# A change to a kernel

A Trainium2 kernel in raw Bass. Each change is traced through the code before it is run; then its result is given, and at the end why.

## The inputs

From the reference program:

~~~python
kernel_name = 'mk_adaln_d1_jaxref_r8_88c12a'
_drawn_inputs = setup_inputs
def setup_inputs(seed: int=0):
    np.random.seed(seed)
    _w = jnp.asarray
    def _L0_attn_setup():
        import math
        import jax, jax.numpy as jnp
        import numpy as np
        B, T, D = (2, 256, 256)
        NH, NKV = (32, 8)
        HD = D // NH
        key = jax.random.key(seed)
        kx, kq, kk, kv, ko = jax.random.split(key, 5)
        s = 1.0 / math.sqrt(D)
        return {'x': jax.random.normal(kx, (B, T, D), dtype=jnp.float32), 'wq': jax.random.normal(kq, (D, NH * HD), dtype=jnp.float32) * s, 'wk': jax.random.normal(kk, (D, NKV * HD), dtype=jnp.float32) * s, 'wv': jax.random.normal(kv, (D, NKV * HD), dtype=jnp.float32) * s, 'wo': jax.random.normal(ko, (NH * HD, D), dtype=jnp.float32) * s}
    _L0_attn_in = _L0_attn_setup()
    def _L0_ffn_setup():
        import jax, jax.numpy as jnp
        import numpy as np
        TOP_K = 4
        key = jax.random.key(seed)
        ks = jax.random.split(key, 8)
        B, S, D, E, H, HS = (2, 256, 256, 16, 128, 512)
        scaled = lambda k, shape, fan: jax.random.normal(k, shape, jnp.float32) * fan ** (-0.5)
        return {'x': jax.random.normal(ks[0], (B, S, D), jnp.float32), 'w_router': scaled(ks[1], (D, E), D), 'we1': scaled(ks[2], (E, D, H), D), 'we3': scaled(ks[3], (E, D, H), D), 'we2': scaled(ks[4], (E, H, D), H), 'ws1': scaled(ks[5], (D, HS), D), 'ws3': scaled(ks[6], (D, HS), D), 'ws2': scaled(ks[7], (HS, D), HS)}
    _L0_ffn_in = _L0_ffn_setup()
    _L0_c = _w((lambda *s: np.random.randn(*s).astype(np.float32) * 0.05)(2, 256))
    _L0_wmod = _w((lambda *s: np.random.randn(*s).astype(np.float32) * 0.05)(256, 6 * 256) * 256 ** (-0.5))
    _d = {'L0_attn_x': _L0_attn_in['x'], 'L0_attn_wq': _L0_attn_in['wq'], 'L0_attn_wk': _L0_attn_in['wk'], 'L0_attn_wv': _L0_attn_in['wv'], 'L0_attn_wo': _L0_attn_in['wo'], 'L0_ffn_w_router': _L0_ffn_in['w_router'], 'L0_ffn_we1': _L0_ffn_in['we1'], 'L0_ffn_we3': _L0_ffn_in['we3'], 'L0_ffn_we2': _L0_ffn_in['we2'], 'L0_ffn_ws1': _L0_ffn_in['ws1'], 'L0_ffn_ws3': _L0_ffn_in['ws3'], 'L0_ffn_ws2': _L0_ffn_in['ws2'], 'L0_c': _L0_c, 'L0_wmod': _L0_wmod}
    _x0 = _d['L0_attn_x']
    _d['L0_attn_x'] = jax.random.normal(jax.random.fold_in(jax.random.key(seed), 1), (2, 1024, 256), dtype=_x0.dtype)
    del _x0
    return _d
def setup_inputs(seed=0):
    import zlib
    import numpy as np
    out = dict(_drawn_inputs(seed))
    spreads = {}
    factors = {}
    for name, (base, spread) in spreads.items():
        noise = np.random.default_rng([zlib.crc32(name.encode()), seed]).standard_normal(out[name].shape)
        drawn = base * np.exp(spread * noise) if base else spread * noise
        out[name] = jnp.asarray(drawn.astype(out[name].dtype))
    for name, factor in factors.items():
        out[name] = (out[name] * factor).astype(out[name].dtype)
    return out
~~~

## The kernel

This version passes the check below. Parts that the changes do not touch are left out, as marked.

~~~python
from contextlib import ExitStack
import concourse.bass as bass
from concourse import mybir
F32 = mybir.dt.float32
F32R = mybir.dt.float32r
BF16 = mybir.dt.bfloat16
U32 = mybir.dt.uint32
ALU = mybir.AluOpType
ACT = mybir.ActivationFunctionType
AX = mybir.AxisListType
P = 128
B, T, D = 2, 1024, 256
NH, NKV, HD = 32, 8, 8
REP = NH // NKV
DC = D // P
TT = 512
TJ = TT // P
NT = B * T // P
GROUPS = B * NKV
TC = T // P
E, H, HS, TOPK = 16, 128, 512, 4
NE = E + HS // H
NEARLY = 4
NLATE = NE - NEARLY
WCOLS = DC * 2 * H + D
W13 = DC * 2 * H
EPS = 1e-5
SCALE = HD ** -0.5
LEAST = -3.0e38
MASKED = -1.0e30
PROD = 4 * HD
STACK = PROD + 2
STEPS = [(0, c, c * P) for c in range(TC // 2)] + [(1, c, max(0, c - TC // 2) * P) for c in range(TC)]
NSTEP = len(STEPS)
def max_units():
    units = []
    for i in range(TC):
        n, key, part = i + 1, 0, 0
        while n >= 4:
            units += [(i, h, 1, key, 4 * P, part) for h in range(REP)]
            n, key, part = n - 4, key + 4 * P, part + 1
        if n >= 2:
            units += [(i, h, 2, key, 2 * P, part) for h in (0, 2)]
            n, key, part = n - 2, key + 2 * P, part + 1
        if n:
            units += [(i, 0, 4, key, P, part)]
    return units
UNITS = max_units()
NU = len(UNITS)
PARTS = 1 + max(u[5] for u in UNITS)
NB = 3
PER_STEP = NU // NSTEP
AHEAD = 2 * PER_STEP
LAG = 2
assert NU % NB == 0 and NU % NSTEP == 0 and NSTEP % (LAG + 1) == 0 and PER_STEP == 3
class Chain:
    def __init__(self, eng, sem, start):
        self.eng, self.sem, self.count, self.start = eng, sem, 0, start
    def link(self, ins):
        self.count += 1
        ins.then_inc(self.sem, 1)
        self.eng.wait_ge(self.sem, self.start + self.count)
def block_kernel(nc, x_in, wq_in, wk_in, wv_in, wo_in, wr_in, we1_in, we3_in, we2_in,
                 ws1_in, ws3_in, ws2_in, c_in, wmod_in, out):
    q_dram = nc.dram_tensor("q_parts", (2, GROUPS * REP * HD, T), F32, kind="Internal").ap()
    k_dram = nc.dram_tensor("k_parts", (2, GROUPS * HD, T), F32, kind="Internal").ap()
    y_dram = nc.dram_tensor("y_sums", (GROUPS, P, T), F32, kind="Internal").ap()
    r_dram = nc.dram_tensor("row_reciprocals", (B, NH, T), F32, kind="Internal").ap()
    x_view = x_in.rearrange("b (n p) d -> p (b n) d", p=P)
    out_view = out.rearrange("b (n p) d -> p (b n) d", p=P)
    whole = ExitStack()
    with whole:
        def sb(stack, name, shape, dt):
            return stack.enter_context(nc.sbuf_tensor(name, shape, dt))
        def sem(name):
            return whole.enter_context(nc.semaphore(name))
        psum = whole.enter_context(nc.psum_tensor("psum", [P, 8, 512], F32))
        bank = [psum[:, i, :] for i in range(8)]
        x_sb = sb(whole, "x_sb", [P, NT, D], F32)
        w_hi = sb(whole, "w_hi", [P, NEARLY, WCOLS], F32R)
        w_lo = sb(whole, "w_lo", [P, NEARLY, WCOLS], F32R)
        gate = sb(whole, "gate", [P, 2, B, D], F32)
        modc = sb(whole, "modc", [P, B, 2, DC, 2], F32)
        ident = sb(whole, "ident", [P, P], F32)
        ident_b = sb(whole, "ident_b", [P, P], BF16)
        wo_sb = sb(whole, "wo_sb", [P, DC, D], F32)
        wr_sb = sb(whole, "wr_sb", [P, DC, E], F32)
        stats = sb(whole, "stats", [P, NT, 6], F32)
        mv = sb(whole, "mv", [P, NT, 2], F32)
        sd = sb(whole, "sd", [P, NT], F32)
        rstd = sb(whole, "rstd", [P, NT], F32)
        def settled(eng):
            eng.sem_inc(passed, 1)
        passed = sem("passed")
        def moments(dve, link, tile):
            settled(dve)
            for j in range(TJ):
                ins = dve.bn_stats(stats[:, tile + j, :], x_sb[:, tile + j, :])
            link(ins)
        def deviations(dve, link, sqrt_ready, sqrt_done):
            settled(dve)
            for j in range(NT):
                ins = dve.bn_aggr(mv[:, j, :], stats[:, j, :])
            link(ins)
            dve.tensor_scalar(sd[:, :], mv[:, :, 1], EPS, None, ALU.add).then_inc(sqrt_ready, 1)
            dve.wait_ge(sqrt_done, 1)
            link(dve.reciprocal(rstd[:, :], sd[:, :]))
        def normalise(dve, tile, xn):
            for j in range(TJ):
                ins = dve.tensor_scalar(xn[:, j, :], x_sb[:, tile + j, :], mv[:, tile + j, 0:1],
                                        rstd[:, bass.ds(tile + j, 1)], ALU.subtract, ALU.mult)
            return ins
        attn = ExitStack()
        qa, qb = [[sb(attn, f"{n}{k}", [P, REP, T], F32R) for k in range(2)] for n in ("qa", "qb")]
        ka, kb = [[sb(attn, f"{n}{k}", [P, T], F32R) for k in range(2)] for n in ("ka", "kb")]
        v_all = sb(attn, "v_all", [P, GROUPS, TC, HD], F32)
        pro = ExitStack()
        wq_sb = sb(pro, "wq_sb", [P, DC, NH * HD], F32)
        wk_sb = sb(pro, "wk_sb", [P, DC, NKV * HD], F32)
        wv_sb = sb(pro, "wv_sb", [P, DC, NKV * HD], F32)
        wmod_sb = sb(pro, "wmod_sb", [P, DC, 6 * D], F32)
        c_sb = sb(pro, "c_sb", [P, DC, B], F32)
        c_rep = sb(pro, "c_rep", [P, DC, B, P], F32)
        g_sign = sb(pro, "g_sign", [P, 2, B, D], F32)
        g_size = sb(pro, "g_size", [P, 2, B, D], F32)
        xn = sb(pro, "xn", [P, 2, TJ, D], F32)
        h_t = sb(pro, "h_t", [P, 2, DC, TT], F32)
        k_parts = sb(pro, "k_parts_sb", [NKV * HD, 2, 2, TT], F32)
        q_parts = [w[:].rearrange("p e n -> p (e n)")[:, 0:2 * DC * TT].rearrange("p (a m t) -> p a m t", a=2, m=DC)
                   for w in (w_hi, w_lo)]
        c_in_s, wmod_s, wqkv_s = sem("c_loaded"), sem("wmod_loaded"), sem("wqkv_loaded")
        x_s = [sem(f"x_loaded_{k}") for k in range(2 * B)]
        consts_s, c_silu, c_repd = sem("consts_ready"), sem("c_silu"), sem("c_repeated")
        modc_mm, gate_mm, mod_done = sem("modc_mm"), sem("gate_mm"), sem("mod_done")
        d1 = sem("dve_chain1")
        var1, sqrt1, xn1 = sem("var1_ready"), sem("sqrt1_done"), sem("xn1_ready")
        xt_full, ht_ready = sem("xt_full"), sem("ht_ready")
        q_full, k_full, v_full = sem("q_full"), sem("k_full"), sem("v_full")
        hi_done, lo_done, v_done = sem("qk_high_done"), sem("qk_low_done"), sem("v_done")
        qk_out = [sem(f"qk_out_{k}") for k in range(2)]
        OUTS1 = 16 * (2 * DC + 2)
        zeros_s = sem("stacks_zeroed")
        MODCOLS = [1, 0, 4, 3]
        QKV = DC + 1
        with nc.Block() as block:
            @block.sync
            def _(sp):
                sp.dma_start(c_sb[:, :, 0], c_in[0, :].rearrange("(c p) -> p c", p=P),
                             allow_slow_non_contiguous=True).then_inc(c_in_s, 16)
                sp.dma_start(c_sb[:, :, 1], c_in[1, :].rearrange("(c p) -> p c", p=P),
                             allow_slow_non_contiguous=True).then_inc(c_in_s, 16)
                for q in range(4):
                    sp.dma_start(x_sb[:, q * TJ:(q + 1) * TJ, :], x_view[:, q * TJ:(q + 1) * TJ, :]).then_inc(x_s[q], 16)
                sp.dma_start(wq_sb[:], wq_in.rearrange("(c p) n -> p c n", p=P)).then_inc(wqkv_s, 16)
                sp.dma_start(wk_sb[:], wk_in.rearrange("(c p) n -> p c n", p=P)).then_inc(wqkv_s, 16)
                sp.dma_start(wv_sb[:], wv_in.rearrange("(c p) n -> p c n", p=P)).then_inc(wqkv_s, 16)
                sp.dma_start(wo_sb[:], wo_in.rearrange("(c p) n -> p c n", p=P)).then_inc(wqkv_s, 16)
# ... lines 158 to 174 left out
            def _(pool):
                pool.dma_start(wmod_sb[:], wmod_in.rearrange("(c p) n -> p c n", p=P)).then_inc(wmod_s, 16)
                pool.memset(ident[:], 0.0).then_inc(consts_s, 1)
                pool.memset(ident_b[:], 0.0).then_inc(consts_s, 1)
                pool.wait_ge(consts_s, 2)
                for m in (ident, ident_b):
                    pool.affine_select(out=m[:, :], in_=m[:, :], compare_op=ALU.not_equal, fill=1.0, base=0,
                                       pattern=[[-1, P]], channel_multiplier=1).then_inc(consts_s, 1)
                for tile in ka + kb + qa + qb:
                    pool.memset(tile[:].bitcast(F32), 0.0).then_inc(zeros_s, 1)
# ... lines 185 to 251 left out
                last.then_inc(gate_mm, 1)
            @block.vector
            def _(dve):
                dve.sem_inc(v_done, 1)
                dve.sem_inc(lo_done, QKV)
                chain = Chain(dve, d1, 0)
                for q in range(2 * B):
                    dve.wait_ge(x_s[q], 16)
                    moments(dve, chain.link, q * TJ)
                dve.wait_ge(c_silu, 1)
                dve.tensor_copy(c_rep[:], c_sb[:].unsqueeze(3).to_broadcast([P, DC, B, P])).then_inc(c_repd, 1)
                deviations(dve, chain.link, var1, sqrt1)
                dve.wait_ge(modc_mm, 1)
                for norm in range(2):
                    cols = bank[5][:, 8 * norm:8 * norm + 8].rearrange("p (k c b) -> p b c k", k=2, c=DC)
                    ins = dve.tensor_copy(modc[:, :, norm, :, :], cols)
                chain.link(ins)
                dve.tensor_scalar(modc[:, :, :, :, 0], modc[:, :, :, :, 0], 1.0, None, ALU.add).then_inc(mod_done, 1)
                dve.wait_ge(mod_done, 1)
                with dve.Fori(0, B) as b:
                    for half in range(2):
                        normalise(dve, b * TC + half * TJ, xn[:, half]).then_inc(xn1, 1)
                    for half in range(2):
                        n = 2 * b + half + 1
                        for c in range(DC):
                            dve.wait_ge(xt_full, DC * (n - 1) + c + 1)
                            dve.tensor_scalar(h_t[:, half, c, :], bank[6 * half + c][:], modc[:, b, 0, c, 0:1],
                                              modc[:, b, 0, c, 1:2], ALU.mult, ALU.add).then_inc(ht_ready, 1)
                    for half in range(2):
                        n = 2 * b + half + 1
                        for m in range(DC):
                            dve.wait_ge(hi_done, QKV * (n - 1) + m + 1)
                            dve.tensor_tensor(out=q_parts[half][:, 1, m, :], in0=bank[2 + m][:],
                                              in1=q_parts[half][:, 0, m, :].bitcast(F32), op=ALU.subtract).then_inc(lo_done, 1)
                        dve.wait_ge(hi_done, QKV * n)
                        dve.tensor_tensor(out=k_parts[:, half, 1, :].bitcast(F32R), in0=bank[4][0:NKV * HD, :],
                                          in1=k_parts[:, half, 0, :], op=ALU.subtract).then_inc(lo_done, 1)
                        dve.wait_ge(v_full, n)
                        dve.tensor_copy(v_all[:, bass.ds(b * NKV, NKV), half * TJ:(half + 1) * TJ, :]
                                        .rearrange("p g j d -> p j g d"),
                                        bank[5][:, 0:TJ * NKV * HD].rearrange("p (j g d) -> p j g d", j=TJ, g=NKV))\
                           .then_inc(v_done, 1)
                dve.wait_ge(gate_mm, 1)
                rows = psum[:, 6:8, :].rearrange("p g (b d) -> p g b d", b=B)
                dve.tensor_scalar(g_sign[:], rows, 0.0, 2.0, ALU.is_ge, ALU.mult)
                chain.link(dve.tensor_scalar(g_size[:], rows, -1.0, 0.25, ALU.mult, ALU.max))
                chain.link(dve.tensor_tensor(out=g_size[:], in0=g_size[:], in1=rows, op=ALU.max))
                for g in range(2):
                    ins = dve.scalar_tensor_tensor(out=gate[:, g, :, :], in0=g_sign[:, g, :, :], scalar=-1.0,
                                                   in1=g_size[:, g, :, :], op0=ALU.add, op1=ALU.mult)
                chain.link(ins)
                dve.tensor_scalar(gate[:, 1, :, :], gate[:, 1, :, :], 1.0 / (TOPK + 1), None, ALU.mult)
        pro.close()
        core = ExitStack()
        probs = sb(core, "probs", [P, LAG + 1, REP, TT], F32)
        v_aug = sb(core, "v_aug", [P, 2, TC, 32], F32)
        y_sb = sb(core, "y_sb", [P, 2, TT], F32)
        max_parts = sb(core, "max_parts", [P, REP, TC, PARTS], F32)
        neg_max = sb(core, "neg_max", [P, 2, REP * TC], F32)
        neg_max_f = sb(core, "neg_max_f", [P, REP * TC], F32)
        neg_max_t = sb(core, "neg_max_t", [2 * REP * TC, P], F32)
        w_raw = sb(core, "w_raw", [P, 2, WCOLS], F32)
        causal = sb(core, "causal", [P, P], BF16)
        ident4 = sb(core, "ident4", [P, REP, P], BF16)
        unit_bank, sum_bank = (4, 5, 6), 7
        qa_in, qb_in, raw_in = [[sem(f"{n}_{k}") for k in range(2)] for n in ("qa_loaded", "qb_loaded", "raw_loaded")]
        row_in, y_out = [[sem(f"{n}_{k}") for k in range(2)] for n in ("max_rows_loaded", "sums_out")]
        consts2, v_aug_s, parts_set = sem("consts2_ready"), sem("v_aug_ready"), sem("max_parts_set")
        unit_full, unit_free = sem("unit_full"), sem("unit_free")
        negm_done, negt_full, negt_done = sem("neg_max_done"), sem("neg_max_t_full"), sem("neg_max_t_done")
        st_full, p_full, p_masked, pv_done = sem("scores_full"), sem("probs_full"), sem("probs_masked"), sem("pv_done")
        y_done, hi2, lo2, d2 = sem("sums_copied"), sem("w_high_done"), sem("w_low_done"), sem("dve_chain2")
        LOADS = 16 * 8
        NDIAG = TC
        def wait_if(eng, s, value):
            if not isinstance(value, int) or value > 0:
                eng.wait_ge(s, value)
        def load_stacks(sp, group, q_tile, k_tile, par, loaded):
            for block8 in range(4):
                row = HD * block8
                q_rows = q_dram[block8 % 2, bass.ds(group * REP * HD, REP * HD), :]
                sp.dma_start(q_tile[par][row:row + HD].bitcast(F32), q_rows.rearrange("(h d) t -> d h t", h=REP))\
                  .then_inc(loaded[par], 16)
                sp.dma_start(k_tile[par][row:row + HD, :].bitcast(F32), k_dram[block8 // 2, bass.ds(group * HD, HD), :])\
                  .then_inc(loaded[par], 16)
        def load_expert(eng, raw, w1, w3, w2, loaded):
            cols = raw[:, 0:W13].rearrange("p (c w h) -> p c w h", c=DC, w=2)
            eng.dma_start(cols[:, :, 0, :], w1.rearrange("(c p) h -> p c h", p=P)).then_inc(loaded, 16)
            eng.dma_start(cols[:, :, 1, :], w3.rearrange("(c p) h -> p c h", p=P)).then_inc(loaded, 16)
            eng.dma_start(raw[:, W13:WCOLS], w2).then_inc(loaded, 16)
        def periods(eng, period):
            period(0, 0)
            period(0, 1)
            with eng.Fori(1, NEARLY // 2) as it:
                period(it, 0)
                period(it, 1)
            with eng.Fori(NEARLY // 2, GROUPS // 2 - 1) as it:
                period(it, 0, weights=False)
                period(it, 1, weights=False)
            period(GROUPS // 2 - 1, 0, last=1)
            period(GROUPS // 2 - 1, 1, last=2)
        def ahead(it, par, s, last):
            for u in range(PER_STEP * s + AHEAD, PER_STEP * (s + 1) + AHEAD):
                if u < NU and last < 2:
                    yield (it + par, 1 - par, u)
                elif u >= NU and last < 1:
                    yield (it + 1, par, u - NU)
        with nc.Block() as block:
            @block.sync
            def _(sp):
                def rows_in(it, par):
                    sp.wait_ge(negt_done, 2 * it + par + 1)
                    for part in range(2):
                        row = PROD + part
                        sp.dma_start(qb[par][row:row + 1].bitcast(F32),
                                     neg_max_t[part * REP * TC:(part + 1) * REP * TC, :]).then_inc(row_in[par], 16)
                def sums_out(group, half):
                    sp.wait_ge(y_done, 2 * group + half + 1)
                    sp.dma_start(y_dram[group, :, half * TT:(half + 1) * TT], y_sb[:, half, :]).then_inc(y_out[half], 16)
                def period(it, par, last=0, weights=True):
                    group = 2 * it + par
                    if last < 2:
                        wait_if(sp, st_full, 2 * NSTEP * group)
                        load_stacks(sp, group + 1, qb, kb, 1 - par, qb_in)
                    if last < 1:
                        sp.wait_ge(unit_full, NU * (group + 1))
                        load_stacks(sp, group + 2, qa, ka, par, qa_in)
                    if weights and last < 1:
                        wait_if(sp, lo2, group - 1)
                        load_expert(sp, w_raw[:, par, :], we1_in[group], we3_in[group], we2_in[group], raw_in[par])
                    if not (isinstance(group, int) and group == 0):
                        sums_out(group - 1, 1)
                    sums_out(group, 0)
                    if last < 2:
                        rows_in(it + par, 1 - par)
                load_stacks(sp, 0, qa, ka, 0, qa_in)
                load_stacks(sp, 0, qb, kb, 0, qb_in)
                load_stacks(sp, 1, qa, ka, 1, qa_in)
                rows_in(0, 0)
                periods(sp, period)
                sums_out(GROUPS - 1, 1)
                for k in range(2):
                    sp.wait_ge(y_out[k], 16 * GROUPS)
            @block.gpsimd
            def _(pool):
                pool.memset(causal[:], 0.0).then_inc(consts2, 1)
                pool.memset(ident4[:], 0.0).then_inc(consts2, 1)
                pool.memset(v_aug[:], 1.0).then_inc(consts2, 1)
                pool.wait_ge(consts2, 3)
                pool.affine_select(out=causal[:, :], in_=causal[:, :], compare_op=ALU.is_ge, fill=MASKED, base=0,
                                   pattern=[[1, P]], channel_multiplier=-1).then_inc(consts2, 1)
                pool.affine_select(out=ident4[:], in_=ident4[:], compare_op=ALU.not_equal, fill=1.0, base=0,
                                   pattern=[[0, REP], [-1, P]], channel_multiplier=1).then_inc(consts2, 1)
                def values(group, par):
                    pool.tensor_copy(v_aug[:, par, :, 0:HD], v_all[:, group, :, :]).then_inc(v_aug_s, 1)
                def period(it, par, last=0, weights=True):
                    group = 2 * it + par
                    for s, (half, c, off) in enumerate(STEPS):
                        if c >= half * (TC // 2):
                            pool.wait_ge(p_full, 2 * NSTEP * group + 2 * s + 2)
                            tile = probs[:, s % (LAG + 1), :, off:off + P]
                            settled(pool)
                            pool.affine_select(out=tile, in_=tile, compare_op=ALU.is_ge, fill=0.0, base=0,
                                               pattern=[[0, REP], [1, P]], channel_multiplier=-1).then_inc(p_masked, 1)
                        if s == 3 and last < 2:
                            wait_if(pool, pv_done, NSTEP * group)
                            values(group + 1, 1 - par)
                        if s == 4 and weights and last < 1:
                            pool.wait_ge(hi2, group + 1)
                            pool.tensor_tensor(out=w_lo[:, group, :], in0=w_raw[:, par, :],
                                               in1=w_hi[:, group, :].bitcast(F32), op=ALU.subtract).then_inc(lo2, 1)
                values(0, 0)
                periods(pool, period)
            @block.scalar
            def _(act):
                def turned(it, par):
                    group = 2 * it + par
                    act.wait_ge(negt_full, group + 1)
                    wait_if(act, row_in[1 - par], 32 * (it + par))
                    act.activation(neg_max_t[:], bank[unit_bank[0]][0:2 * REP * TC, 0:P], ACT.Copy).then_inc(negt_done, 1)
                def sums(group, half):
                    act.wait_ge(pv_done, NSTEP * group + (TC // 2, NSTEP)[half])
                    wait_if(act, y_out[half], 16 * group)
                    act.activation(y_sb[:, half, :], bank[sum_bank][:, :], ACT.Copy).then_inc(y_done, 1)
                def period(it, par, last=0, weights=True):
                    group = 2 * it + par
                    for s, (half, c, off) in enumerate(STEPS):
                        wait_if(act, pv_done, NSTEP * group + s - LAG)
                        for pair in range(2):
                            act.wait_ge(st_full, 2 * NSTEP * group + 2 * s + pair + 1)
                            act.activation(probs[:, s % (LAG + 1), 2 * pair:2 * pair + 2, off:TT],
                                           psum[:, 2 * pair:2 * pair + 2, off:TT], ACT.Exp, scale=SCALE).then_inc(p_full, 1)
                        if s == 1 and not (isinstance(group, int) and group == 0):
                            sums(group - 1, 1)
                        if s == 5:
                            sums(group, 0)
                        if s == 3 and weights and last < 1:
                            act.wait_ge(raw_in[par], 48 * (it + 1))
                            act.activation(w_hi[:, group, :], w_raw[:, par, :], ACT.Copy).then_inc(hi2, 1)
                        if s == NSTEP - 2 and last < 2:
                            turned(it + par, 1 - par)
                turned(0, 0)
                periods(act, period)
                sums(GROUPS - 1, 1)
            @block.tensor
            def _(pe):
                def unit(it, par, u):
                    i, h0, nh, key, w, _ = UNITS[u]
                    group, bk = 2 * it + par, bank[unit_bank[u % NB]]
                    if u == 0:
                        pe.wait_ge(qa_in[par], LOADS * (it + 1))
                    wait_if(pe, unit_free, NU * group + u - NB + 1)
                    if u == NB:
                        wait_if(pe, negt_done, group)
                    diag = key + w == (i + 1) * P
                    for k in range(nh):
                        last = pe.matmul(bk[:, k * w:(k + 1) * w], qa[par][:, h0 + k, i * P:(i + 1) * P],
                                         ka[par][:, key:key + w], start=(k == 0),
                                         stop=(k == nh - 1 and not diag), skip_group_check=True)
                    if diag:
                        last = pe.matmul(bk[:, 0:nh * w].rearrange("p (k w) -> p k w", k=nh)[:, :, w - P:w],
                                         causal[:], ident4[:, 0:nh, :], start=False, stop=True, skip_group_check=True)
                    last.then_inc(unit_full, 1)
                def turn(it, par, followed):
                    group = 2 * it + par
                    pe.wait_ge(negm_done, group + 1)
                    pe.wait_ge(unit_free, NU * (group + 1) + followed)
                    settled(pe)
                    pe.transpose(bank[unit_bank[0]][0:2 * REP * TC, 0:P],
                                 neg_max[:].rearrange("p a n -> p (a n)"), ident[:]).then_inc(negt_full, 1)
                def scores(it, par, s, pair):
                    half, c, off = STEPS[s]
                    group = 2 * it + par
                    if s == 0 and pair == 0:
                        pe.wait_ge(qb_in[par], LOADS * (it + 1))
                        pe.wait_ge(row_in[par], 32 * (it + 1))
                    wait_if(pe, p_full, 2 * NSTEP * group + 2 * s + pair - 1)
                    for h in (2 * pair, 2 * pair + 1):
                        last = pe.matmul(bank[h][:, off:TT], kb[par][:, c * P:(c + 1) * P],
                                         qb[par][:, h, half * TT + off:(half + 1) * TT],
                                         start=True, stop=True)
                    last.then_inc(st_full, 1)
                def product(it, par, s):
                    half, c, off = STEPS[s]
                    group = 2 * it + par
                    if s == 0:
                        pe.wait_ge(v_aug_s, group + 1)
                    if c == 0:
                        wait_if(pe, y_done, 2 * group + half)
                    pe.wait_ge(p_full, 2 * NSTEP * group + 2 * s + 2)
                    if c >= half * (TC // 2):
                        pe.wait_ge(p_masked, NDIAG * group + c + 1)
                    for h in range(REP):
                        last = pe.matmul(bank[sum_bank][32 * h:32 * h + 32, off:TT], v_aug[:, par, c, :],
                                         probs[:, s % (LAG + 1), h, off:TT], start=(c == 0),
                                         stop=(c == (TC // 2, TC)[half] - 1), skip_group_check=True)
                    last.then_inc(pv_done, 1)
                def period(it, par, last=0, weights=True):
                    for s in range(NSTEP):
                        units = list(ahead(it, par, s, last))
                        if s == NSTEP - 1 and last < 2:
                            turn(it + par, 1 - par, followed=1 if last == 0 else 0)
                        for k in range(PER_STEP):
                            if k < 2:
                                scores(it, par, s, k)
                            elif s >= LAG:
                                product(it, par, s - LAG)
                            elif par == 1:
                                product(it, 0, s - LAG + NSTEP)
                            elif not isinstance(it, int) or it > 0:
                                product(it - 1, 1, s - LAG + NSTEP)
                            if k < len(units):
                                unit(*units[k])
                pe.wait_ge(consts2, 5)
                pe.wait_ge(parts_set, 3)
                for u in range(NU):
                    unit(0, 0, u)
                for u in range(AHEAD):
                    if u == NB:
                        turn(0, 0, followed=1)
                    unit(0, 1, u)
                periods(pe, period)
                for s in range(NSTEP - LAG, NSTEP):
                    product(GROUPS // 2 - 1, 1, s)
            @block.vector
            def _(dve):
                def unit(it, par, u):
                    i, h0, nh, key, w, part = UNITS[u]
                    group = 2 * it + par
                    dve.wait_ge(unit_full, NU * group + u + 1)
                    dve.tensor_reduce(out=max_parts[:, h0:h0 + nh, i, part],
                                      in_=bank[unit_bank[u % NB]][:, 0:nh * w].rearrange("p (k w) -> p k w", k=nh),
                                      axis=AX.X, op=ALU.max).then_inc(unit_free, 1)
                    if u == NU - 1:
                        dve.wait_ge(unit_free, NU * (group + 1))
                        wait_if(dve, negm_done, group)
                        chain = Chain(dve, d2, 2 * group)
                        chain.link(dve.tensor_reduce(out=neg_max_f[:], in_=max_parts[:].rearrange("p h i a -> p (h i) a"),
                                                     axis=AX.X, op=ALU.max, negate=True))
                        wait_if(dve, negt_full, group)
                        chain.link(dve.tensor_copy(neg_max[:, 0, :].bitcast(F32R), neg_max_f[:]))
                        dve.tensor_tensor(out=neg_max[:, 1, :].bitcast(F32R), in0=neg_max_f[:], in1=neg_max[:, 0, :],
                                          op=ALU.subtract).then_inc(negm_done, 1)
                def period(it, par, last=0, weights=True):
                    for s in range(NSTEP):
                        for at in ahead(it, par, s, last):
                            unit(*at)
                dve.memset(max_parts[:], LEAST).then_inc(parts_set, 1)
                for par in range(2):
                    dve.memset(kb[par][PROD:STACK, :].bitcast(F32), 1.0).then_inc(parts_set, 1)
                dve.wait_ge(parts_set, 3)
                for u in range(NU):
                    unit(0, 0, u)
                for u in range(AHEAD):
                    unit(0, 1, u)
                periods(dve, period)
        core.close()
        attn.close()
        moe = ExitStack()
        h2_hi = sb(moe, "h2_hi", [P, DC, B * T], F32R)
        h2_lo = sb(moe, "h2_lo", [P, DC, B * T], F32R)
        CWR = 3 * E
        cw_t = sb(moe, "cw_t", [CWR, B * T], BF16)
        sel = sb(moe, "sel", [CWR, E, P], BF16)
        post = ExitStack()
        l_sb = sb(post, "l_sb", [P, B, T // 4], F32)
        y_t = sb(post, "y_t", [P, 2, DC, TT], F32)
        r_t = sb(post, "r_t", [P, 2, DC, TT], F32)
        att = sb(post, "att", [P, TJ, D], F32)
        xn2 = sb(post, "xn2", [P, 2, TJ, D], F32)
        h2 = sb(post, "h2", [P, 2, DC, TT], F32)
        iota16 = sb(post, "iota16", [P, E], F32)
        lg = sb(post, "lg", [P, NT, E], F32)
        lmax = sb(post, "lmax", [P, NT], F32)
        top = sb(post, "top", [P, NT, 8], F32)
        top_i = sb(post, "top_i", [P, NT, 8], U32)
        top_f = sb(post, "top_f", [P, NT, 8], F32)
        hit = sb(post, "hit", [P, NT, TOPK, E], F32)
        cw = sb(post, "cw", [P, NT, E], F32)
        cw_rest = sb(post, "cw_rest", [P, NT, E], F32)
        wsum = sb(post, "wsum", [P, NT], F32)
        cw_parts = sb(post, "cw_parts", [P, NT, 3, E], BF16)
        l_recip, r_out = sem("l_reciprocal"), sem("r_out")
        l_in = [sem(f"l_loaded_{b}") for b in range(B)]
        y_in = [sem(f"y_loaded_{k}") for k in range(2)]
        yn_done, att_full, att_done = sem("yn_done"), sem("att_full"), sem("att_gated")
        var2, sqrt2, xn2_done = sem("var2_ready"), sem("sqrt2_done"), sem("xn2_done")
        xt2_full, h2_done, h2_hi_s, h2_lo_s = sem("xt2_full"), sem("h2_done"), sem("h2_high_done"), sem("h2_low_done")
        lg_full, lg_ready, lg_exp, cwp_done = sem("logits_full"), sem("logits_ready"), sem("logits_exp"), sem("cw_parts_done")
        cwt_full, consts3, d3 = sem("cw_t_full"), sem("consts3_ready"), sem("dve_chain3")
        NLINK3 = 2
        lg_bank, cwt_bank = 4, (5, 6)
        with nc.Block() as block:
            @block.sync
            def _(sp):
                for b in range(B):
                    rows = y_dram[b * NKV:(b + 1) * NKV].rearrange("g (h r) (q t) -> g h r q t", r=32, q=4)
                    sp.dma_start(l_sb[:, b, :], rows[:, :, HD, :, :]).then_inc(l_in[b], 16)
                for b in range(B):
                    sp.wait_ge(l_recip, b + 1)
                    sp.dma_start(r_dram[b].rearrange("n (q t) -> (n q) t", q=4), l_sb[:, b, :]).then_inc(r_out, 16)
                sp.wait_ge(r_out, 16 * B)
                with sp.Fori(0, B) as b:
                    for half in range(2):
                        toks = slice(half * TT, (half + 1) * TT)
                        sp.wait_ge(att_full, 2 * b + half + 1)
                        for m in range(DC):
                            src = r_dram[b, 16 * m:16 * m + 16, toks].unsqueeze(1).to_broadcast([16, HD, TT])
                            sp.dma_start(r_t[:, half, m, :], src).then_inc(y_in[half], 16)
                            src = y_dram[bass.ds(b * NKV + 4 * m, 4), :, toks].rearrange("g (h r) t -> g h r t", r=32)
                            sp.dma_start(y_t[:, half, m, :], src[:, :, 0:HD, :]).then_inc(y_in[half], 16)
            @block.gpsimd
            def _(pool):
                pool.iota(iota16[:], pattern=[[1, E]], base=0, channel_multiplier=0,
                          allow_small_or_imprecise_dtypes=True).then_inc(consts3, 1)
# ... lines 627 to 697 left out
            def _(dve):
# ... lines 699 to 703 left out
                with dve.Fori(0, B) as b:
                    for half in range(2):
# ... lines 706 to 715 left out
                        moments(dve, chain.link, tile)
                        assert chain.count == NLINK3
                chain = Chain(dve, d3, NLINK3 * 2 * B)
                link = chain.link
# ... lines 720 to 773 left out
        def weights(e):
            return (w_hi[:, e, :], w_lo[:, e, :]) if e < NEARLY else (wl_hi[:, e - NEARLY, :], wl_lo[:, e - NEARLY, :])
        with nc.Block() as block:
            @block.sync
            def _(sp):
                for k in range(NLATE):
# ... lines 780 to 782 left out
                    if e < E:
                        load_expert(sp, wl_raw[:, k % 2, :], we1_in[e], we3_in[e], we2_in[e], wl_in[k % 2])
                    else:
                        cols = slice((e - E) * H, (e - E + 1) * H)
                        load_expert(sp, wl_raw[:, k % 2, :], ws1_in[:, cols], ws3_in[:, cols], ws2_in[cols, :], wl_in[k % 2])
# ... lines 788 to 792 left out
            def _(pool):
                for k in range(NLATE):
                    pool.wait_ge(wl_in[k % 2], 48 * (k // 2 + 1))
                    pool.tensor_copy(wl_hi[:, k, :], wl_raw[:, k % 2, :]).then_inc(wl_hi_s, 1)
                    pool.wait_ge(wl_hi_s, k + 1)
                    pool.tensor_tensor(out=wl_lo[:, k, :], in0=wl_raw[:, k % 2, :], in1=wl_hi[:, k, :].bitcast(F32),
                                       op=ALU.subtract).then_inc(wl_lo_s, 1)
            @block.scalar
            def _(act):
                with act.Fori(0, B * T // TT) as t:
                    def high(e):
                        if e < E:
                            act.wait_ge(cw_used, E * t + e + 1 + 2)
                        else:
                            act.wait_ge(mult_done, NE * t + e + 1 + 2)
                        act.wait_ge(down_done, NE * t + e - 1 + 2)
                        act.activation(g_hi[:, e % 2, :], mid[:, e % 2, :], ACT.Copy).then_inc(ghi_done, 1)
# ... lines 810 to 819 left out
            def _(pe):
                pe.sem_inc(down_done, 2)
                with pe.Fori(0, B * T // TT) as t:
                    at = t * TT
                    def up(e):
                        hi, lo = weights(e)
# ... lines 826 to 829 left out
                        for m in range(2):
                            n = 0
                            for w, h in ((hi, h2_hi), (lo, h2_hi), (hi, h2_lo)):
                                for c in range(DC):
                                    col = c * 2 * H + m * H
                                    last = pe.matmul(bank[2 * m + e % 2][:], w[:, col:col + H], h[:, c, bass.ds(at, TT)],
                                                     start=(n == 0), stop=(n == 5))
                                    n += 1
                        last.then_inc(up_full, 1)
                        if e < E:
                            pe.wait_ge(cw_used, E * t + e - 1 + 2)
                            settled(pe)
                            pe.matmul(bank[4 + e % 2][:], sel[:, e, :], cw_t[:, bass.ds(at, TT)], start=True, stop=True)\
                              .then_inc(cw_full, 1)
                    def down(e):
                        hi, lo = weights(e)
                        pe.wait_ge(glo_done, NE * t + e + 1 + 2)
                        if e == 0:
                            pe.wait_ge(y_read, t + 1)
                        for g, w in ((g_hi, hi), (g_lo, hi), (g_hi, lo)):
                            for j in range(TJ):
                                first = e == 0 and g is g_hi and w is hi and j % 2 == 0
                                last = pe.matmul(bank[6 + j // 2][:, (j % 2) * D:(j % 2 + 1) * D],
                                                 g[:, e % 2, j * P:(j + 1) * P], w[:, W13:WCOLS],
                                                 start=first, stop=(e == NE - 1 and w is lo), skip_group_check=True)
                        last.then_inc(down_done, 1)
                    for e in range(NE):
# ... lines 857 to 867 left out
                    def low(e):
                        dve.wait_ge(ghi_done, NE * t + e + 1)
                        dve.tensor_tensor(out=g_lo[:, e % 2, :], in0=mid[:, e % 2, :], in1=g_hi[:, e % 2, :].bitcast(F32),
                                          op=ALU.subtract).then_inc(glo_done, 1)
# ... lines 872 to 892 left out
_INS = ["L0_attn_x", "L0_attn_wq", "L0_attn_wk", "L0_attn_wv", "L0_attn_wo", "L0_ffn_w_router", "L0_ffn_we1",
        "L0_ffn_we3", "L0_ffn_we2", "L0_ffn_ws1", "L0_ffn_ws3", "L0_ffn_ws2", "L0_c", "L0_wmod"]
def kernel(**inputs):
# ... lines 896 to 901 left out
    for name in _INS:
        a = _np.ascontiguousarray(inputs[name])
        arrays[f"in_{name}_dram"] = a
        args.append(nc.dram_tensor(f"in_{name}_dram", a.shape, _mybir.dt.from_np(a.dtype), kind="ExternalInput").ap())
    args.append(nc.dram_tensor("out_0_dram", (B, T, D), _mybir.dt.float32, kind="ExternalOutput").ap())
# ... lines 907 to 910 left out
~~~

## The check

Each version is built for the chip and then run in the instruction-level simulator with its race detector on. The run must end, and the outputs must be finite and agree with the reference within bounds. A version can fail by a data race, a semaphore race, a deadlock, NaN or inf, wrong values, a read of memory that it has not written, or a refusal by the build. The simulator fills memory that was never written with NaN and refuses most reads of bytes that still belong to an earlier tile.

## Change 1, to the kernel above

~~~diff
--- before.py
+++ after.py
@@ -49,10 +49,11 @@
 NU = len(UNITS)
 PARTS = 1 + max(u[5] for u in UNITS)
 NB = 3
-PER_STEP = NU // NSTEP
-AHEAD = 2 * PER_STEP
+WITH = [4, 3, 2, 1, 4, 4, 4, 4, 4, 3, 2, 1]
+AHEAD = sum(WITH[9:])
+TURN = 10
 LAG = 2
-assert NU % NB == 0 and NU % NSTEP == 0 and NSTEP % (LAG + 1) == 0 and PER_STEP == 3
+assert sum(WITH) == NU and NU % NB == 0 and NSTEP % (LAG + 1) == 0
 class Chain:
     def __init__(self, eng, sem, start):
         self.eng, self.sem, self.count, self.start = eng, sem, 0, start
@@ -351,7 +352,7 @@
             period(GROUPS // 2 - 1, 0, last=1)
             period(GROUPS // 2 - 1, 1, last=2)
         def ahead(it, par, s, last):
-            for u in range(PER_STEP * s + AHEAD, PER_STEP * (s + 1) + AHEAD):
+            for u in range(sum(WITH[:s]) + AHEAD, sum(WITH[:s + 1]) + AHEAD):
                 if u < NU and last < 2:
                     yield (it + par, 1 - par, u)
                 elif u >= NU and last < 1:
@@ -448,7 +449,7 @@
                         if s == 3 and weights and last < 1:
                             act.wait_ge(raw_in[par], 48 * (it + 1))
                             act.activation(w_hi[:, group, :], w_raw[:, par, :], ACT.Copy).then_inc(hi2, 1)
-                        if s == NSTEP - 2 and last < 2:
+                        if s == 10 and last < 2:
                             turned(it + par, 1 - par)
                 turned(0, 0)
                 periods(act, period)
@@ -506,22 +507,30 @@
                                          probs[:, s % (LAG + 1), h, off:TT], start=(c == 0),
                                          stop=(c == (TC // 2, TC)[half] - 1), skip_group_check=True)
                     last.then_inc(pv_done, 1)
+                def products(it, par, s):
+                    if s >= LAG:
+                        product(it, par, s - LAG)
+                    elif par == 1:
+                        product(it, 0, s - LAG + NSTEP)
+                    elif not isinstance(it, int) or it > 0:
+                        product(it - 1, 1, s - LAG + NSTEP)
                 def period(it, par, last=0, weights=True):
                     for s in range(NSTEP):
                         units = list(ahead(it, par, s, last))
-                        if s == NSTEP - 1 and last < 2:
-                            turn(it + par, 1 - par, followed=1 if last == 0 else 0)
-                        for k in range(PER_STEP):
-                            if k < 2:
-                                scores(it, par, s, k)
-                            elif s >= LAG:
-                                product(it, par, s - LAG)
-                            elif par == 1:
-                                product(it, 0, s - LAG + NSTEP)
-                            elif not isinstance(it, int) or it > 0:
-                                product(it - 1, 1, s - LAG + NSTEP)
-                            if k < len(units):
-                                unit(*units[k])
+                        if s == TURN and last == 1:
+                            turn(it + par, 1 - par, followed=0)
+                        def some(n):
+                            for _ in range(min(n, len(units))):
+                                at = units.pop(0)
+                                if at[2] == NB:
+                                    turn(it + par, 1 - par, followed=1)
+                                unit(*at)
+                        scores(it, par, s, 0)
+                        some(1)
+                        scores(it, par, s, 1)
+                        some(1)
+                        products(it, par, s)
+                        some(2)
                 pe.wait_ge(consts2, 5)
                 pe.wait_ge(parts_set, 3)
                 for u in range(NU):
~~~

### Trace

1. The hunks, in order.
 - Constants: `PER_STEP` goes; `WITH`, `AHEAD = sum(WITH[9:])` and `TURN = 10` come; the assert changes. No buffer.
 - `ahead`: the ranges of maximum units per step; used by PE (banks 4 to 6, `unit_full`, `unit_free`) and by DVE.
 - ACT `period`: `s == NSTEP - 2` becomes `s == 10`; governs `turned` (`neg_max_t`, `negt_done`).
 - PE `period`: `products` is factored out, and `some(n)` issues units and calls `turn` just before the unit with `at[2] == NB`; for `last == 1` the turn is at the start of step `TURN`.

2. Numbers. `max_units()` gives for i = 0..7: 1, 2, 3, 4, 5, 6, 7, 8 units, so NU = 36. `STEPS` has 4 + 8 = 12 entries, NSTEP = 12. `WITH` sums to 4+3+2+1 = 10, plus 5·4 = 20, plus 3+2+1 = 6: 36. 36 % 3 and 12 % 3 are 0, so the assert holds. AHEAD = 6, as before, so the prologue `for u in range(AHEAD)` is unaltered. Is `PER_STEP` still used elsewhere? The printed uses were the old assert, `ahead` and the PE loop; all three are replaced.

3. Ranges of `ahead`, first to last:
 - s=0: 6..9; s=1: 10..12; s=2: 13, 14; s=3: 15; s=4: 16..19; s=5: 20..23; s=6: 24..27; s=7: 28..31; s=8: 32..35.
 - s=9: 36..38, that is units 0, 1, 2 of group+2; s=10: 39, 40, units 3 and 4; s=11: 41, unit 5.
 Unit 35 falls in s=8, so a step never mixes groups. `some(1)`, `some(1)`, `some(2)` issue up to 4, the maximum of `WITH`; none is dropped. DVE runs the same generator, so its `unit_full` order matches PE's order.

4. Does `at[2] == NB` fire only where intended? u = 3 of the first branch would need u < 6, which never arises inside a period. In the second branch u-NU = 3 occurs only at s=10, so there is one `turn` per period with `last == 0`. Its arguments `(it + par, 1 - par)` name group+1 and the unit is of group+2, as the prologue pairs group 0's turn with group 1's unit 3. For `last == 1` no unit of group+2 exists, and the `TURN` branch issues the turn with `followed=0`. For `last == 2` none is needed.

5. Bank 4 under the turn. `pe.wait_ge(unit_free, NU * (group + 1) + followed)` with followed=1 waits until unit 0 of the following group, the last user of bank 4, has been reduced. The transpose then writes `bank[unit_bank[0]]`; unit 3 writes the same bank and must first wait `if u == NB: wait_if(pe, negt_done, group)`. That protects ACT's read in `turned`. No bank conflict follows from the order of accesses.

6. Can the turn's own waits be met at step 10 of period(0,0)? `negm_done` >= 2 needs DVE's unit 35 of group 1, issued by PE in s=8; the chain also needs `negt_full` >= 1, met in the prologue by `turn(0, 0, followed=1)`. `unit_free` >= 36·2 + 1 = 73 needs unit 0 of group 2, issued in s=9. Unit 0 waits `qa_in[0]` >= 128·2; SP loads group 2's stacks into `qa[0]` after `unit_full` >= 36, and ahead of that it loads qb for group 1 with no unmet wait (`st_full` 0). So the transpose runs and `negt_full` reaches 2.

7. Who then provides `negt_done` for unit 3? PE at s=10 of period(0,0), in program order:
 - `scores(it, par, s, 0)`: `st_full` becomes 2·10 + 1 = 21;
 - `some(1)`: pops `(1, 0, 3)`, issues the turn, then `unit(1, 0, 3)`, where group = 2 and the wait is `negt_done` >= 2;
 - only after that `scores(it, par, s, 1)`, which would make `st_full` 22.
 `negt_done` is 1 from `turned(0, 0)` before the periods. The second increment is `turned(0, 1)`, in ACT's period(0,0).

8. ACT at s=10: it first runs `for pair in range(2)`, each with `act.wait_ge(st_full, 2 * NSTEP * group + 2 * s + pair + 1)`, i.e. 21 and then 22. `if s == 10 and last < 2: turned(it + par, 1 - par)` stands after that loop. So ACT cannot reach `turned(0, 1)` until `st_full` is 22. PE cannot issue the scores for 22 until `negt_done` is 2. Each waits on the other, and both streams execute their waits in order.

9. Is there a way out? Nothing else in the printed kernel increments `st_full` or `negt_done`: the first comes only from `scores`, the second only from `turned`. Could the wait in `unit` move behind the second pair? It is a `pe.wait_ge` in PE's own stream, ahead of the later matmuls. The Trainium skill's tensor engine page lets the queue pull only weight loads ahead of in-flight matmuls, and keeps the matmuls themselves in program order; so `scores` pair 1 cannot pass. The old code differed: unit 3 came at s=11, after both pairs of step 10 were issued, so ACT's `turned` at s=10 could run.

10. Might ACT be stopped earlier for another reason, or a fault come first? At s=10 it waits `pv_done` >= 8; `products` at PE's s=9 issues step 7, the eighth product, so that is met. `sums(group, 0)` at s=5 needs `pv_done` >= 4, products 0 to 3, issued by PE's s=5; at that point PE's next waits are for `p_full`, `unit_free` and the mask. Is the s=5 product blocked by ACT? `product` of step 3 needs `p_full` >= 8 and `p_masked` >= 4, both from steps before s=5, so it proceeds.

11. Remaining places. `products` in period(0,0) with s < 2: `par == 0` and `it` = 0, so nothing is issued, as before. The dynamic loops behave as before, with `it` above 0 or not an int. DVE's `max_parts` reuse is still ordered by `chain.link`. Both Pool and SP depend on `p_full` and `y_done`, which stop when ACT stops.

12. Weighing. Slots, banks and counts of units, and the turn's arguments, all close. The one failure is the cycle of steps 7 and 8: PE's unit 3 of group 2, placed between the two score pairs of step 10, waits for a `turned` that ACT does only after the second pair. It is met in the first period on every schedule, before anything of it could reach an output. No race is seen ahead of it. The forecast is a deadlock.

Verdict before the run: it deadlocks (chance of passing: 3 in 100).

### Result

The version deadlocked.

~~~text
DeadlockException: Deadlock detected!
simulate(): machine quiescent with 30 timeline(s) still parked — deadlock:
  core 0 I-1070: parked on SemWait { wait: SyncWait { sync_type: semaphore, id: 148, ant_name: Some("probs_full"), wait_mode: sem_ge_imm, wait_value: Some(22), wait_reg: None }, receive_overhead_ns: 8 }
  core 0 I-1392: parked on SemWait { wait: SyncWait { sync_type: semaphore, id: 147, ant_name: Some("scores_full"), wait_mode: sem_ge_imm, wait_value: Some(22), wait_reg: None }, receive_overhead_ns: 8 }
  core 0 I-2433: parked on SemWait { wait: SyncWait { sync_type: semaphore, id: 146, ant_name: Some("neg_max_t_done"), wait_mode: sem_ge_imm, wait_value: Some(2), wait_reg: None }, receive_overhead_ns: 29 }
  core 0 I-4659: parked on SemWait { wait: SyncWait { sync_type: semaphore, id: 142, ant_name: Some("unit_full"), wait_mode: sem_ge_imm, wait_value: Some(76), wait_reg: None }, receive_overhead_ns: 7 }
[cut]
~~~

## Trying a fix

Steps 7 and 8 found this cycle: `neg_max_t_done` 2 is PE's wait in unit 3, `scores_full` 22 ACT's. `probs_full` 22 is Pool's mask at step 10; `unit_full` 76 = 72 + 3 + 1 is DVE's. `turned` must precede ACT's step 10.

~~~diff
--- before.py
+++ after.py
@@ -450,5 +450,5 @@
                             act.wait_ge(raw_in[par], 48 * (it + 1))
                             act.activation(w_hi[:, group, :], w_raw[:, par, :], ACT.Copy).then_inc(hi2, 1)
-                        if s == 10 and last < 2:
+                        if s == TURN - 1 and last < 2:
                             turned(it + par, 1 - par)
                 turned(0, 0)
~~~

After step 9 `p_full` is 20 in the first period, enough for PE's first pair of step 10 (19) and second (20). The turn between them needs units reduced by DVE, nothing further from ACT, so `turned` can raise `negt_done`. With `last == 1` the turn precedes step 10 and also pairs. `row_in` for the current group was already needed at step 0. The remaining risk is a race or second stall from the new unit counts; none is found. Chance of passing: 89 in 100.

The patched version passed the check.

The run confirms that moving `turned` to ACT's step 9 cures the deadlock; the patched version was not run on a chip. `WITH` and the turn at unit 3 stay. The patch gives up `turned` after ACT's step 10 exponentials, which now wait for it. "`turned` must precede ACT's step 10" is too strong: it need only precede the wait for `st_full` 22, so placing it between ACT's two pairs, or placing unit 3 after PE's second pair, would also break the cycle.

## Why change 1 failed

The code decides this: a circular wait between in-order streams. An increment that one engine waits for has to be reachable by the other without anything issued behind that wait. Before the change unit 3 stood at step 11, with both score pairs of step 10 already issued, so `turned` after ACT's pair loop was safe. A chip would hang too; the Trainium skill's page on hangs names unsatisfiable waits as a cause. Not run on a chip.

The trace in hindsight. Steps 7 and 8 decided it, and step 9 closed the ways out. The counts of units and the waits recount correctly.

Step 11 is right that ACT's stop reaches SP, but imprecise about what holds SP here: "Both Pool and SP depend on `p_full` and `y_done`, which stop when ACT stops". ACT's `sums(0, 0)` at step 5 has already made `y_done` 1, which is all `sums_out(0, 0)` needs. SP stops in `rows_in(0, 1)` on `negt_done` 2. Step 2's list of three printed uses of `PER_STEP` is one short: `AHEAD = 2 * PER_STEP` is a fourth, which the diff also replaces, so nothing follows from it.

The patched version's pass settles the doubts of steps 4 and 5, the turn's arguments and bank 4, for the simulator only. No second fault showed, and none of the deciding steps rested on left-out lines.

To carry over. When a schedule change moves an instruction that waits on another engine between two issues, check whether that engine must first consume the later issue before it reaches the increment waited for.
